# A change to a kernel

A Trainium2 kernel in raw Bass. Each change is traced through the code before it is run; then its result is given, and at the end why.

## The inputs

From the reference program:

~~~python
kernel_name = 'mk_prb_d1_jaxref_r8_8ea115'
_drawn_inputs = setup_inputs
def setup_inputs(seed: int=0):
    np.random.seed(seed)
    _w = jnp.asarray
    def _L0_attn_setup():
        import jax, jax.numpy as jnp
        import numpy as np
        N_EMBD = 128
        N_HEAD = 16
        HEAD_DIM = N_EMBD // N_HEAD
        LATENT_DIM = N_EMBD // 2
        B, T = (4, 256)
        key = jax.random.key(seed)
        ks = jax.random.split(key, 5)
        def init(k, fan_in, fan_out):
            bound = 1.0 / np.sqrt(fan_in)
            return jax.random.uniform(k, (fan_in, fan_out), jnp.float32, -bound, bound)
        return {'x': jax.random.normal(ks[0], (B, T, N_EMBD), jnp.float32), 'Wc_down': init(ks[1], N_EMBD, LATENT_DIM), 'Wq_up': init(ks[2], LATENT_DIM, N_EMBD), 'Wkv_up': init(ks[3], LATENT_DIM, 2 * HEAD_DIM), 'Wc_proj': init(ks[4], N_EMBD, N_EMBD)}
    _L0_attn_in = _L0_attn_setup()
    def _L0_ffn_setup():
        import jax, jax.numpy as jnp
        import numpy as np
        B, S, D, F, E, NS, K = (2, 128, 128, 512, 8, 8, 2)
        FS = F // NS
        key = jax.random.key(seed)
        ks = jax.random.split(key, 8)
        scale = 0.02
        return {'hidden_states': jax.random.normal(ks[0], (B, S, D), jnp.float32), 'gate_W': jax.random.normal(ks[1], (E, D), jnp.float32) * scale, 'w1_e': jax.random.normal(ks[2], (E, D, F), jnp.float32) * scale, 'w3_e': jax.random.normal(ks[3], (E, D, F), jnp.float32) * scale, 'w2_e': jax.random.normal(ks[4], (E, F, D), jnp.float32) * scale, 'w1_s': jax.random.normal(ks[5], (NS, D, FS), jnp.float32) * scale, 'w3_s': jax.random.normal(ks[6], (NS, D, FS), jnp.float32) * scale, 'w2_s': jax.random.normal(ks[7], (NS, FS, D), jnp.float32) * scale}
    _L0_ffn_in = _L0_ffn_setup()
    _d = {'L0_attn_x': _L0_attn_in['x'], 'L0_attn_Wc_down': _L0_attn_in['Wc_down'], 'L0_attn_Wq_up': _L0_attn_in['Wq_up'], 'L0_attn_Wkv_up': _L0_attn_in['Wkv_up'], 'L0_attn_Wc_proj': _L0_attn_in['Wc_proj'], 'L0_ffn_gate_W': _L0_ffn_in['gate_W'], 'L0_ffn_w1_e': _L0_ffn_in['w1_e'], 'L0_ffn_w3_e': _L0_ffn_in['w3_e'], 'L0_ffn_w2_e': _L0_ffn_in['w2_e'], 'L0_ffn_w1_s': _L0_ffn_in['w1_s'], 'L0_ffn_w3_s': _L0_ffn_in['w3_s'], 'L0_ffn_w2_s': _L0_ffn_in['w2_s']}
    _x0 = _d['L0_attn_x']
    _d['L0_attn_x'] = jax.random.normal(jax.random.fold_in(jax.random.key(seed), 1), (8, 512, 128), dtype=_x0.dtype)
    del _x0
    return _d
def setup_inputs(seed=0):
    import zlib
    import numpy as np
    out = dict(_drawn_inputs(seed))
    spreads = {}
    factors = {'L0_attn_Wc_down': 2.803,
     'L0_attn_Wq_up': 8.0,
     'L0_attn_Wkv_up': 2.872,
     'L0_attn_Wc_proj': 2.883,
     'L0_ffn_gate_W': 8.0,
     'L0_ffn_w1_e': 8.0,
     'L0_ffn_w3_e': 8.0,
     'L0_ffn_w2_e': 8.0,
     'L0_ffn_w1_s': 8.0,
     'L0_ffn_w3_s': 8.0,
     'L0_ffn_w2_s': 8.0}
    for name, (base, spread) in spreads.items():
        noise = np.random.default_rng([zlib.crc32(name.encode()), seed]).standard_normal(out[name].shape)
        drawn = base * np.exp(spread * noise) if base else spread * noise
        out[name] = jnp.asarray(drawn.astype(out[name].dtype))
    for name, factor in factors.items():
        out[name] = (out[name] * factor).astype(out[name].dtype)
    return out
~~~

## The kernel

This version passes the check below. Parts that the changes do not touch are left out, as marked.

~~~python
from contextlib import ExitStack
import concourse.bass as bass
from concourse import mybir
F32 = mybir.dt.float32
BF16 = mybir.dt.bfloat16
U32 = mybir.dt.uint32
I32 = mybir.dt.int32
ALU = mybir.AluOpType
ACT = mybir.ActivationFunctionType
AX = mybir.AxisListType
P = 128
D = 128
LAT = 64
HEADS, HD = 16, 8
GROUPS = 4
HG = HEADS // GROUPS
TB = 4
T = TB * P
B = 8
NT = B * TB
N = NT * P
EXPERTS, TOPK = 8, 2
# ... lines 23 to 29 left out
TILES = N * TOPK // P + EXPERTS
# ... lines 31 to 35 left out
PARTS = 3
MROW = 96
STACKED = MROW + PARTS
PAYLOAD = 3 + PARTS
PCOL = {0: 0, 1: 512, 3: 896, 2: 1024}
PCOLS = 1280
A_BANKS = [(3, 0, 1), (3, 1, 1), (3, 2, 1), (3, 3, 1), (2, 0, 1), (2, 1, 1), (2, 2, 1), (2, 3, 1),
# ... lines 43 to 55 stand in the diff
    at = []
    def put(time, *item):
        at.append((time, len(at), item))
# ... lines 59 to 62 left out
    for g in range(GROUPS):
# ... lines 64 to 68 left out
        for i in range(NB):
            put(start + pace["b"] + pace["group"] * i / NB, "b", g, i)
        put(start + pace["pv"], "pv", g)
# ... lines 72 to 78 stand in the diff
                pace["first"] + (pace["end"] - pace["first"]) * (n - early) / (units - early))
    for n in range(units):
# ... lines 81 to 85 left out
        if n:
            put(due(n) + 0.75 * span, "fin", n - 1)
# ... lines 88 to 108 stand in the diff
    return 0 if isinstance(b, int) and b == 0 else each * b + (first - each)
def sequences(eng, run):
    run(0, FIRST)
    with eng.Fori(1, B - 1) as b:
        run(b, MID)
# ... lines 114 to 124 stand in the diff
        def bank(name, shape):
            return ctx.enter_context(nc.psum_tensor(name, shape, F32))
# ... lines 127 to 139 stand in the diff
        w13_now = sb("w13_now", [P, 2, 2, F])
        w2_now = sb("w2_now", [P, 2, FC, D])
        wdown = sb("wdown", [P, P])
        wq = sb("wq", [P, P])
# ... lines 144 to 146 left out
        gwT = sb("gwT", [P, EXPERTS])
        ident = sb("ident", [P, P])
        ident16 = sb("ident16", [P, P], BF16)
        never = sb("never", [P, P], BF16)
        earlier = sb("earlier", [P, P], BF16)
        ones16 = sb("ones16", [P, P], BF16)
        count_i = sb("count_i", [P, P], I32)
        count_f = sb("count_f", [P, P])
        lane_i = sb("lane_i", [P, 1], I32)
# ... lines 156 to 158 left out
        minus_half = sb("minus_half", [P, NT])
        zeros = sb("zeros", [P, P])
        x_all = sb("x_all", [P, NT, D])
        xnT = sb("xnT", [P, N])
        stats = sb("stats", [P, NT, 6])
        meanvar = sb("meanvar", [P, NT, 2])
        vareps = sb("vareps", [P, NT])
        rstd = sb("rstd", [P, NT])
# ... lines 167 to 175 left out
        row_i = sb("row_i", [P, TOPK, NT], I32)
        col_f = sb("col_f", [P, TOPK, NT])
# ... lines 178 to 186 stand in the diff
        experts = sb("experts", [1, TILES], I32)
        ids_now = sb("ids_now", [P, PER], U32)
        gates_now = sb("gates_now", [P, PER])
        latT = sb("latT", [P, T])
        qparts = sb("qparts", [P, PARTS, T], BF16)
        qleft = sb("qleft", [P, T])
        qst = sb("qst", [P, HEADS, T], BF16)
        kleft = sb("kleft", [P, TB, HD])
        krows = sb("krows", [P, TB, P], BF16)
        kst = sb("kst", [P, T], BF16)
        vaug = sb("vaug", [P, TB, 32])
# ... lines 198 to 200 left out
        mT = sb("mT", [PARTS * HG, T], BF16)
        probT = sb("probT", [P, 2, HG, PCOLS])
        hraw = sb("hraw", [P, T])
        dinv = sb("dinv", [P, TB * HG])
        y = sb("y", [P, TB, D])
        yT = sb("yT", [P, T])
# ... lines 207 to 209 left out
        ga = sb("ga", [P, F])
# ... lines 211 to 217 stand in the diff
        room = [spare[:, N + NE * i:N + NE * (i + 1)] for i in range(14)]
        (lshift, lexp, probs, same, first, probs2, second, weight, cumul, rank, thresh, restart, picked,
# ... lines 220 to 225 left out
        xn_dram = nc.dram_tensor("xn_scratch", (N + P, D), F32, kind="Internal").ap()
        r_dram = nc.dram_tensor("routed_scratch", (N + P, D), F32, kind="Internal").ap()
        s_w = [sem(f"weights_loaded_{e}") for e in range(1 + EXPERTS)]
        s_small = sem("small_weights_loaded")
        s_zero = sem("buffers_zeroed")
        s_const = sem("constants_made")
        s_gwT = sem("gate_weights_turned")
        s_gwTs = sem("gate_weights_saved")
        s_xl = [sem(f"x_loaded_{c}") for c in range(B)]
        s_vareps = sem("variance_ready")
        s_rstd = sem("rstd_ready")
# ... lines 237 to 241 left out
        s_lread = sem("logits_read")
# ... lines 243 to 245 left out
        s_spare = sem("routing_done_with_room")
# ... lines 247 to 252 stand in the diff
        s_table = sem("table_ready")
# ... lines 254 to 263 stand in the diff
        s_mparts = sem("maxima_parts_ready")
        s_mT = sem("maxima_turned")
        s_mst = sem("maxima_stored")
        s_m = [sem(f"maxima_loaded_{g}") for g in range(GROUPS)]
        s_b = sem("b_scored")
        s_exp = sem("b_exped")
        s_pv = sem("heads_summed")
# ... lines 271 to 278 stand in the diff
        s_g = sem("g_ready")
# ... lines 280 to 290 left out
        s_res = sem("result_ready")
        s_rl = [sem(f"routed_rows_loaded_{k}") for k in range(2)]
        s_merged = sem("merged")
# ... lines 294 to 301 stand in the diff
            return PER * b - PER
        def staged(b, j):
# ... lines 304 to 311 stand in the diff
            x_tiles = x.rearrange("b (t p) d -> b p t d", p=P)
            out_tiles = out.rearrange("b (t p) d -> b p t d", p=P)
            for c in range(B):
                sp.dma_start(x_all[:, TB * c:TB * c + TB, :], x_tiles[c]).then_inc(s_xl[c], 16)
            sp.dma_start(gw[:], gate_W).then_inc(s_small, 16)
            sp.wait_ge(s_zero, 1)
            sp.dma_start(wdown[:, 0:LAT], Wc_down).then_inc(s_small, 16)
            sp.dma_start(wq[0:LAT, :], Wq_up).then_inc(s_small, 16)
            sp.dma_start(wkv[0:LAT, :], Wkv_up).then_inc(s_small, 16)
            sp.dma_start(wproj[:], Wc_proj).then_inc(s_small, 16)
            for c in range(B):
                sp.wait_ge(s_norm, c + 1)
                rows = xn_dram[c * T:(c + 1) * T, :].rearrange("(t p) d -> p t d", p=P)
                sp.dma_start(rows, xn[:, TB * c:TB * c + TB, :]).then_inc(s_xnst, 16)
# ... lines 326 to 376 left out
            def sequence(b, kind):
# ... lines 378 to 383 left out
                if kind == LAST:
                    sp.wait_ge(s_scat, 16 * (1 + TILES))
                    for c in range(B + 2):
                        if c < B:
                            if c >= 2:
                                sp.wait_ge(s_merged, c - 1)
                            rows = r_dram[c * T:(c + 1) * T, :].rearrange("(t p) d -> p t d", p=P)
                            sp.dma_start(rbuf[:, c % 2, :].rearrange("p (t d) -> p t d", d=D), rows).then_inc(s_rl[c % 2], 16)
                        if 2 <= c < B + 1:
                            sp.wait_ge(s_merged, c - 1)
                            sp.dma_start(out_tiles[c - 2], x_all[:, TB * (c - 2):TB * (c - 1), :]).then_inc(s_out, 16)
                    sp.wait_ge(s_res, B)
                    sp.dma_start(out_tiles[B - 1], x_all[:, TB * (B - 1):TB * B, :]).then_inc(s_out, 16)
            sequences(sp, sequence)
            sp.wait_ge(s_out, 16 * B)
        @block.tensor
        def _(pe):
            def transposes(of, eye, where, done):
                for t in range(TB):
                    last = nc.tensor.transpose(where(t), of(t), eye)
# ... lines 404 to 436 stand in the diff
                        scores_b(b, kind, item)
# ... lines 438 to 458 stand in the diff
                    if n < FC:
                        nc.tensor.matmul(gb[:], w1[:, 0, n * P:(n + 1) * P], xnT[:, bass.ds(b * T, T)], start=True,
# ... lines 461 to 466 left out
                elif what == "u":
                    n = item[1]
                    pe_wait(s_h, units(b) + n)
# ... lines 470 to 480 left out
                elif what == "fin":
# ... lines 482 to 490 left out
                    else:
# ... lines 492 to 496 left out
                        for c in range(FC):
                            last = nc.tensor.matmul(slotb[:, 0:D], hid[:, n % 2, c * P:(c + 1) * P], w2_now[:, j % 2, c, :],
                                                    start=(c == 0), stop=(c == FC - 1))
                        last.then_inc(s_fin, 1)
# ... lines 501 to 505 left out
                elif what == "slot":
                    i = item[1]
                    if i == 0:
                        pe.wait_ge(s_spare, 1)
# ... lines 510 to 517 stand in the diff
                for c in range(FC):
                    last = nc.tensor.matmul(o[:, c * P:(c + 1) * P], w13_now[:, j % 2, which, c * P:(c + 1) * P],
                                            xsT[:, j % 2, :], start=(c == 0), stop=True, skip_group_check=True)
                last.then_inc(done, 1)
# ... lines 522 to 526 left out
            def pe_wait(s, n):
                if not (isinstance(n, int) and n == 0):
                    pe.wait_ge(s, n)
            def scores_a(b, kind, item):
                _, g, i = item
                t, h0, n = A_BANKS[i]
                if (g, i) == (0, 0):
# ... lines 534 to 540 stand in the diff
                diagonal = o[:, 0:n * keys].rearrange("p (h s) -> p h s", h=n)[:, :, t * P:keys]
                nc.tensor.matmul(diagonal, ident16[:], never[:].unsqueeze(1).broadcast_to([P, n, P]), start=False,
                                 stop=True, skip_group_check=True).then_inc(s_a, 1)
            def scores_b(b, kind, item):
                _, g, i = item
# ... lines 546 to 552 stand in the diff
                        w = T - s * P
# ... lines 554 to 559 left out
                else:
                    eye = ident16[:].unsqueeze(1).broadcast_to([P, 2, P])
# ... lines 562 to 586 stand in the diff
                pe.wait_ge(s_norm, c + 1)
# ... lines 588 to 591 left out
                if c == 0:
                    pe.wait_ge(s_gwTs, 1)
                else:
                    logits(c - 1)
            logits(B - 1)
# ... lines 597 to 602 stand in the diff
        @block.scalar
        def _(act):
# ... lines 605 to 607 left out
            for c in range(B):
# ... lines 609 to 618 stand in the diff
                    act.wait_ge(s_lread, 1)
# ... lines 620 to 636 stand in the diff
                    act.wait_ge(s_b, B_ALL * b + NB * g + i + 1)
                    if i == 0:
                        if kind == FIRST and g == 0:
                            act.wait_ge(s_place, 1)
                            act.wait_ge(s_xnst, 16 * (B + 1))
                        if kind != FIRST or g >= 2:
                            act.wait_ge(s_pv, GROUPS * b + max(g - 1, 0))
# ... lines 644 to 661 stand in the diff
                elif what == "g":
# ... lines 663 to 667 left out
                elif what == "xs":
# ... lines 669 to 671 left out
                    nc.scalar.copy(xsT[:, j % 2, :], slotb[:, 0:P]).then_inc(s_xsT, 1)
                elif what == "fin" and item[1] >= FC:
# ... lines 674 to 676 left out
                    nc.scalar.activation(ys[:, j % 3, :], slotb[:, 0:D], ACT.Copy, scale=gates_now[:, j:j + 1]).then_inc(s_ys, 1)
# ... lines 678 to 682 left out
        def _(dve):
            count = {"local": 0, "base": 0}
            def link(ins):
                count["local"] += 1
# ... lines 687 to 693 stand in the diff
                return ap.rearrange("p (e t) -> p e t", e=EXPERTS)
            def spread(ap, n):
                return ap.unsqueeze(2).broadcast_to([ap.shape[0], ap.shape[1], n])
            def tt(o, a, c, op):
# ... lines 698 to 704 stand in the diff
                link(nc.vector.tensor_scalar(by_token(weight), count_f[:, 0:EXPERTS].unsqueeze(1).broadcast_to([P, NT, EXPERTS]),
# ... lines 706 to 719 left out
                tt(by_expert(mask16).rearrange("p e t -> p t e"), by_token(first), by_token(second), ALU.add).then_inc(s_mask, 1)
            def place():
# ... lines 722 to 761 left out
                link(nc.vector.tensor_copy(experts[:], experts_f[:]))
# ... lines 763 to 783 stand in the diff
                link(nc.vector.scalar_tensor_tensor(out=col[:, 0], in0=col[:, 1], scalar=float(P), in1=col[:, 0],
# ... lines 785 to 790 left out
                dve.sem_inc(s_table, 1)
            def do(b, kind, item):
                what = item[0]
                if what == "choose":
# ... lines 795 to 802 stand in the diff
                    dve.wait_ge(s_scat, 16 * (tiles(b) + 1))
                    n = SHARE[kind]
                    nc.vector.tensor_copy(ids_now[:, 0:n], ids[:, bass.ds(tiles(b), n)])
# ... lines 806 to 822 stand in the diff
                    nc.vector.tensor_copy(krows[:, :, 48:72], krows[:, :, 0:24]).then_inc(s_krows, 1)
                elif what == "a":
                    _, g, i = item
                    t, h0, n = A_BANKS[i]
# ... lines 827 to 833 stand in the diff
                    m = nmax[:, :, HG * g:HG * g + HG]
                    dve.wait_ge(s_amax, A_ALL * b + NA * (g + 1))
                    if kind != FIRST or g:
                        dve.wait_ge(s_mT, GROUPS * b + g)
# ... lines 838 to 840 left out
                    tt(mparts[:, :, 2, :], mleft[:], mparts[:, :, 1, :], ALU.subtract).then_inc(s_mparts, 1)
                elif what == "maxima":
                    g = item[1]
# ... lines 844 to 861 stand in the diff
                    if kind != FIRST or n:
# ... lines 863 to 875 left out
                elif what == "merge":
                    c = item[1]
                    dve.wait_ge(s_rl[c % 2], 16 * (c // 2 + 1))
                    rows = x_all[:, TB * c:TB * c + TB, :].rearrange("p t d -> p (t d)")
                    tt(rows, rows, rbuf[:, c % 2, :], ALU.add).then_inc(s_merged, 1)
                elif what == "out":
                    filled(b, kind, item)
# ... lines 883 to 900 stand in the diff
                link(last)
                for t in range(TB * c, TB * c + TB):
                    last = nc.vector.bn_aggr(meanvar[:, t, :], stats[:, t, :])
# ... lines 904 to 917 stand in the diff
            link(nc.vector.tensor_scalar(pad_row[:], lane[:], float(PAD), None, ALU.add))
            link(nc.vector.tensor_scalar(pad_minus[:], pad_row[:], -1.0, None, ALU.mult))
            links["ahead"] = count["local"]
# ... lines 921 to 951 stand in the diff
            def gather(b, j):
                nc.gpsimd.indirect_dma_start(xs[:, j % 3, :], None, xn_dram,
# ... lines 954 to 963 stand in the diff
                    pool.wait_ge(s_ids, b)
                    pool.sem_inc(s_apart, 1)
                    for j in range(3):
                        gather(b, j)
                elif what == "xs":
                    j = item[1] - FC
                    if j + 3 < SHARE[kind]:
                        pool.wait_ge(s_xsT, tiles(b) + j + 1)
                        pool.sem_inc(s_apart, 1)
                        gather(b, j + 3)
                elif what == "fin" and item[1] >= FC:
                    j = item[1] - FC
                    pool.wait_ge(s_ys, tiles(b) + j + 2)
                    pool.sem_inc(s_apart, 1)
# ... lines 978 to 1004 left out
~~~

## The check

Each version is built for the chip and then run in the instruction-level simulator with its race detector on. The run must end, and the outputs must be finite and agree with the reference within bounds. A version can fail by a data race, a semaphore race, a deadlock, NaN or inf, wrong values, a read of memory that it has not written, or a refusal by the build. The simulator fills memory that was never written with NaN and refuses most reads of bytes that still belong to an earlier tile.

## Change 1, to the kernel above

~~~diff
--- before.py
+++ after.py
@@ -43,13 +43,14 @@
            (1, 0, 2), (1, 2, 2), (0, 0, 4)]
 B_BANKS = [(h, 1, (0,)) for h in range(HG)] + [(h, 1, (1, 3)) for h in range(HG)] + [(0, 2, (2,)), (2, 2, (2,))]
 NA, NB = len(A_BANKS), len(B_BANKS)
-RING = 2
+RING = 4
+DEEP = 3
 A_ALL, B_ALL = GROUPS * NA, GROUPS * NB
 FIRST, MID, LAST = "first", "middle", "last"
 SHARE = {FIRST: 0, MID: PER, LAST: REST}
 UNITS = {kind: FC + SHARE[kind] for kind in SHARE}
-PACE = {FIRST: dict(first=14, group=13, turn=14.5, b=20.5, pv=35, heads=37.5, early=3, end=96),
-        MID: dict(first=11, group=13, turn=14.5, b=20.5, pv=35, heads=37.5, early=4, end=92),
+PACE = {FIRST: dict(first=14, group=13, turn=14.5, b=20.5, pv=35, heads=37.5, early=3, end=90),
+        MID: dict(first=11, group=12, turn=13.5, b=19.5, pv=33.5, heads=36, early=4, end=94),
         LAST: dict(first=11, group=11, turn=12.5, b=18.5, pv=31, heads=33.5, early=4, end=66)}
 def plan(kind):
     pace = PACE[kind]
@@ -72,7 +73,8 @@
         put(start + pace["heads"], "heads", g)
     last = pace["first"] + pace["group"] * (GROUPS - 1) + pace["heads"]
     put(last + 2, "turn")
-    put(max(last + 4, pace["end"] - 0.5), "project")
+    put(last + 4, "project")
+    put(last + 6.5, "out")
     units, early = UNITS[kind], pace["early"]
     def due(n):
         return (pace["first"] * n / early if n <= early else
@@ -88,21 +90,23 @@
         put(due(n) + 0.8 * span, "mul", n)
     put(due(units) - 0.6, "fin", units - 1)
     if kind == FIRST:
-        put(11, "choose")
-        put(12, "prefix")
-        put(13, "place")
+        put(0, "choose")
+        put(8, "prefix")
+        put(8.1, "place")
         for i in range(NT):
-            put(16 + 2.3 * i, "slot", i)
-        put(92, "table")
+            put(12 + 2.2 * i, "hot", i)
+            put(12 + 2.2 * (i + 1.5), "slot", i)
+        put(88, "table")
     else:
         put(5, "ids")
     if kind == LAST:
         for c in range(B):
             put(pace["end"] + 3 + c, "merge", c)
-    put(200, "out")
     return [item for _, _, item in sorted(at)]
-def uses_misc(item):
+def in_turn(item):
     return item[0] in ("latent", "query", "keys", "kstack", "maxima", "heads", "turn", "out")
+def in_ring(item):
+    return item[0] in ("a", "b", "pv") or in_turn(item)
 def places(items, wanted):
     return {item: n for n, item in enumerate(i for i in items if wanted(i))}
 def before(b, first, each):
@@ -114,11 +118,11 @@
     run(B - 1, LAST)
 def build(nc, x, Wc_down, Wq_up, Wkv_up, Wc_proj, gate_W, w1_e, w3_e, w2_e, w1_s, w3_s, w2_s, out):
     items = {kind: plan(kind) for kind in (FIRST, MID, LAST)}
-    misc_at = {kind: places(items[kind], uses_misc) for kind in items}
-    MISC_FIRST, MISC_MID = len(misc_at[FIRST]), len(misc_at[MID])
-    ring_items = {kind: [i for i in items[kind] if i[0] in ("a", "b")] for kind in items}
-    ring_at = {kind: {item: n for n, item in enumerate(ring_items[kind])} for kind in items}
-    assert (A_ALL + B_ALL) % RING == 0
+    turn_at = {kind: places(items[kind], in_turn) for kind in items}
+    TURNS = len(turn_at[MID])
+    ring_items = {kind: [i for i in items[kind] if in_ring(i)] for kind in items}
+    ring_at = {kind: places(items[kind], in_ring) for kind in items}
+    assert ring_items[FIRST][-RING:] == ring_items[MID][-RING:]
     with ExitStack() as ctx:
         def sb(name, shape, dt=F32):
             return ctx.enter_context(nc.sbuf_tensor(name, shape, dt))
@@ -127,13 +131,10 @@
         def sem(name):
             return ctx.enter_context(nc.semaphore(name))
         ring = bank("ring", [P, RING, 512])
-        pvb = bank("pvb", [P, 512])
         gb = bank("gb", [P, 512])
         ub = bank("ub", [P, 512])
         acc = bank("acc", [P, 512])
-        misc = bank("misc", [P, 512])
         slotb = bank("slotb", [P, 512])
-        misc16 = misc[:].bitcast(BF16)
         w13 = sb("w13", [P, 1 + EXPERTS, 2, F])
         w1, w3 = w13[:, :, 0, :], w13[:, :, 1, :]
         w2 = sb("w2", [P, 1 + EXPERTS, FC, D])
@@ -178,9 +179,9 @@
         row_f = sb("row_f", [P, TOPK, NT])
         gate_f = sb("gate_f", [P, TOPK, NT])
         payload = sb("payload", [P, TOPK, NT, PAYLOAD], BF16)
-        row_hot = sb("row_hot", [P, 2, TOPK, P], BF16)
-        col_hot = sb("col_hot", [P, 2, TOPK, TILES], BF16)
-        loaded = sb("loaded", [P, 2, TOPK, PAYLOAD, TILES], BF16)
+        row_hot = sb("row_hot", [P, DEEP, TOPK, P], BF16)
+        col_hot = sb("col_hot", [P, DEEP, TOPK, TILES], BF16)
+        loaded = sb("loaded", [P, DEEP, TOPK, PAYLOAD, TILES], BF16)
         ids = sb("ids", [P, TILES], U32)
         gates = sb("gates", [P, TILES])
         experts_f = sb("experts_f", [1, TILES])
@@ -211,7 +212,8 @@
         hid = sb("hid", [P, 2, F])
         ys = sb("ys", [P, 3, D])
         accs = sb("accs", [P, T])
-        rbuf = sb("rbuf", [P, 2, TB * D])
+        found_room = sb("found", [P, PAYLOAD * TILES])
+        rbuf = loaded[:].rearrange("p i k c n -> p (i k c n)").bitcast(F32)[:, 0:2 * TB * D].rearrange("p (k f) -> p k f", k=2)
         spare = probT[:].rearrange("p a h c -> p (a h c)")
         xn = spare[:, 0:N].rearrange("p (t d) -> p t d", d=D)
         NE = NT * EXPERTS
@@ -247,6 +249,7 @@
         s_place = sem("places_ready")
         s_hot = sem("one_hot_tiles_ready")
         s_made0 = sem("constants_begun")
+        s_ident = sem("identity_made")
         s_made = sem("slot_operands_made_vector")
         s_madep = sem("slot_operands_made_pool")
         s_slot = sem("slots_added")
@@ -254,10 +257,12 @@
         s_ids = sem("ids_ready")
         s_lat = sem("latent_ready")
         s_q1 = sem("query_first_part")
+        s_qread = sem("query_read")
         s_q = sem("query_parts_ready")
         s_qst0 = sem("query_parts_stored")
         s_qst = sem("query_stack_loaded")
         s_krows = sem("key_rows_ready")
+        s_kread = sem("keys_read")
         s_kst = sem("key_stack_ready")
         s_a = sem("a_scored")
         s_amax = sem("a_maxed")
@@ -271,8 +276,7 @@
         s_hraw = sem("heads_saved")
         s_y = sem("heads_normed")
         s_yT = sem("yT_ready")
-        s_misc = sem("misc_filled")
-        s_free = sem("misc_read")
+        s_misc = sem("turned_or_product_in_ring")
         s_xs = [sem(f"slot_rows_gathered_{k}") for k in range(3)]
         s_xt = sem("slot_rows_turning")
         s_xsT = sem("slot_rows_turned")
@@ -294,8 +298,8 @@
         s_out = sem("result_stored")
         s_dve = sem("vector_step")
         s_apart = sem("waits_carried")
-        def misc_use(b, kind, item):
-            return before(b, MISC_FIRST, MISC_MID) + misc_at[kind][item]
+        def turns(b, kind, item):
+            return TURNS * b + turn_at[kind][item] + 1
         def units(b):
             return before(b, UNITS[FIRST], UNITS[MID])
         def tiles(b):
@@ -304,8 +308,17 @@
             return 16 * (((PER + 1 - j % 2) // 2) * (b - 1) + j // 2 + 1)
         def gathered(b, j):
             return 16 * (((PER + 2 - j % 3) // 3) * (b - 1) + j // 3 + 1)
-        def scores_out(kind, item):
+        def bank_of(kind, item):
             return ring[:, ring_at[kind][item] % RING, :]
+        def bank16(kind, item):
+            return bank_of(kind, item).bitcast(BF16)
+        def read(b, item):
+            what, g = item[0], item[1] if len(item) > 1 else 0
+            return {"latent": (s_lat, b + 1), "query": (s_qread, b + 1), "keys": (s_kread, b + 1),
+                    "kstack": (s_kst, b + 1), "maxima": (s_mT, GROUPS * b + g + 1), "heads": (s_y, GROUPS * b + g + 1),
+                    "turn": (s_yT, b + 1), "out": (s_res, b + 1), "pv": (s_hraw, GROUPS * b + g + 1),
+                    "a": (s_amax, A_ALL * b + NA * g + item[-1] + 1 if what == "a" else 0),
+                    "b": (s_exp, B_ALL * b + NB * g + item[-1] + 1 if what == "b" else 0)}[what]
         block = ctx.enter_context(nc.Block())
         @block.sync
         def _(sp):
@@ -404,33 +417,28 @@
                 last.then_inc(done, 1)
             def do(b, kind, item):
                 what = item[0]
-                if uses_misc(item):
-                    n = misc_use(b, kind, item)
-                    if item != ("latent",) or kind != FIRST:
-                        pe.wait_ge(s_free, n)
+                if in_ring(item):
+                    k = ring_at[kind][item]
+                    o = bank_of(kind, item)
+                    if k >= RING:
+                        pe.wait_ge(*read(b, ring_items[kind][k - RING]))
+                    elif kind != FIRST:
+                        past = [n for n in range(len(ring_items[MID])) if n % RING == k][-1]
+                        pe.wait_ge(*read(b - 1, ring_items[MID][past]))
                 if what == "latent":
-                    nc.tensor.matmul(misc[:], wdown[:], xnT[:, bass.ds(b * T, T)], start=True, stop=True).then_inc(s_misc, 1)
+                    nc.tensor.matmul(o, wdown[:], xnT[:, bass.ds(b * T, T)], start=True, stop=True).then_inc(s_misc, 1)
                 elif what == "query":
                     pe.wait_ge(s_lat, b + 1)
-                    nc.tensor.matmul(misc[:], wq[:], latT[:], start=True, stop=True).then_inc(s_misc, 1)
+                    nc.tensor.matmul(o, wq[:], latT[:], start=True, stop=True).then_inc(s_misc, 1)
                 elif what == "keys":
                     for t in range(TB):
-                        last = nc.tensor.matmul(misc[:, t * 2 * HD:(t + 1) * 2 * HD], latT[:, t * P:(t + 1) * P],
+                        last = nc.tensor.matmul(o[:, t * 2 * HD:(t + 1) * 2 * HD], latT[:, t * P:(t + 1) * P],
                                                 wkv[:], start=(t == 0), stop=True, skip_group_check=True)
                     last.then_inc(s_misc, 1)
                 elif what == "kstack":
                     pe.wait_ge(s_krows, b + 1)
-                    transposes(lambda t: krows[:, t, :], ident16[:], lambda t: misc16[:, t * P:(t + 1) * P], s_misc)
+                    transposes(lambda t: krows[:, t, :], ident16[:], lambda t: bank16(kind, item)[:, t * P:(t + 1) * P], s_misc)
                 elif what in ("a", "b"):
-                    k = ring_at[kind][item]
-                    past = ring_items[kind][k - RING]
-                    if k < RING:
-                        if kind != FIRST:
-                            pe.wait_ge(s_exp, B_ALL * b)
-                    elif past[0] == "a":
-                        pe.wait_ge(s_amax, A_ALL * b + NA * past[1] + past[2] + 1)
-                    else:
-                        pe.wait_ge(s_exp, B_ALL * b + NB * past[1] + past[2] + 1)
                     if what == "a":
                         scores_a(b, kind, item)
                     else:
@@ -438,21 +446,21 @@
                 elif what == "maxima":
                     pe.wait_ge(s_mparts, GROUPS * b + item[1] + 1)
                     transposes(lambda t: mparts[:, t].rearrange("p i h -> p (i h)"), ident16[:],
-                               lambda t: misc16[0:PARTS * HG, t * P:(t + 1) * P], s_misc)
+                               lambda t: bank16(kind, item)[0:PARTS * HG, t * P:(t + 1) * P], s_misc)
                 elif what == "pv":
-                    pv(b, kind, item[1])
+                    pv(b, item[1], o)
                 elif what == "heads":
                     pe.wait_ge(s_hraw, GROUPS * b + item[1] + 1)
-                    transposes(lambda t: hraw[:, t * P:(t + 1) * P], ident[:], lambda t: misc[:, t * P:(t + 1) * P], s_misc)
+                    transposes(lambda t: hraw[:, t * P:(t + 1) * P], ident[:], lambda t: o[:, t * P:(t + 1) * P], s_misc)
                 elif what == "turn":
                     pe.wait_ge(s_y, GROUPS * (b + 1))
-                    transposes(lambda t: y[:, t, :], ident[:], lambda t: misc[:, t * P:(t + 1) * P], s_misc)
+                    transposes(lambda t: y[:, t, :], ident[:], lambda t: o[:, t * P:(t + 1) * P], s_misc)
                 elif what == "project":
                     pe.wait_ge(s_yT, b + 1)
                     nc.tensor.matmul(acc[:], wproj[:], yT[:], start=False, stop=True, skip_group_check=True).then_inc(s_accfull, 1)
                 elif what == "out":
                     pe.wait_ge(s_accs, b + 1)
-                    transposes(lambda t: accs[:, t * P:(t + 1) * P], ident[:], lambda t: misc[:, t * P:(t + 1) * P], s_misc)
+                    transposes(lambda t: accs[:, t * P:(t + 1) * P], ident[:], lambda t: o[:, t * P:(t + 1) * P], s_misc)
                 elif what == "g":
                     n = item[1]
                     pe_wait(s_gfree, units(b) + n)
@@ -510,8 +518,8 @@
                     pe.wait_ge(s_made, i + 1)
                     pe.wait_ge(s_madep, i + 1)
                     for k in range(TOPK):
-                        ins = nc.tensor.matmul(slotb[:, 0:PAYLOAD * TILES], row_hot[:, i % 2, k, :],
-                                               loaded[:, i % 2, k].rearrange("p c n -> p (c n)"),
+                        ins = nc.tensor.matmul(slotb[:, 0:PAYLOAD * TILES], row_hot[:, i % DEEP, k, :],
+                                               loaded[:, i % DEEP, k].rearrange("p c n -> p (c n)"),
                                                start=(i == 0 and k == 0), stop=(i == NT - 1 and k == TOPK - 1))
                     ins.then_inc(s_slot, 1)
             def expert_product(o, which, j, done):
@@ -534,7 +542,7 @@
                     pe.wait_ge(s_qst, 16 * PARTS * PARTS * (b + 1))
                     pe.wait_ge(s_kst, b + 1)
                 keys = (t + 1) * P
-                o = scores_out(kind, item)
+                o = bank_of(kind, item)
                 for h in range(n):
                     nc.tensor.matmul(o[:, h * keys:(h + 1) * keys], qst[0:MROW, HG * g + h0 + h, t * P:(t + 1) * P],
                                      kst[0:MROW, 0:keys], start=(h == 0), stop=False, skip_group_check=True)
@@ -546,7 +554,7 @@
                 h0, n, key_tiles = B_BANKS[i]
                 if i == 0:
                     pe.wait_ge(s_m[g], 16 * (b + 1))
-                o = scores_out(kind, item)
+                o = bank_of(kind, item)
                 col = 0
                 for h in range(h0, h0 + n):
                     for s in key_tiles:
@@ -562,25 +570,22 @@
                     diagonal = (o.rearrange("p (c w) -> p c w", w=P)[:, 0:4:3, :] if n == 1 else
                                 o.rearrange("p (n c) -> p n c", n=2)[:, :, 0:P])
                 nc.tensor.matmul(diagonal, never[:], eye, start=False, stop=True, skip_group_check=True).then_inc(s_b, 1)
-            def pv(b, kind, g):
+            def pv(b, g, o):
                 pe.wait_ge(s_exp, B_ALL * b + NB * (g + 1))
-                if kind == FIRST and g == 0:
-                    pe.wait_ge(s_lread, 1)
-                pe_wait(s_hraw, GROUPS * b + g)
                 for s in range(TB):
                     for h in range(HG):
                         c = PCOL[s]
-                        last = nc.tensor.matmul(pvb[32 * h:32 * h + 32, s * P:T], vaug[:, s, :],
+                        last = nc.tensor.matmul(o[32 * h:32 * h + 32, s * P:T], vaug[:, s, :],
                                                 probT[:, g % 2, h, c:c + T - s * P], start=(s == 0),
                                                 stop=(s == TB - 1), skip_group_check=True)
                 last.then_inc(s_pv, 1)
-            pe.wait_ge(s_const, 1)
+            pe.wait_ge(s_ident, 1)
             pe.wait_ge(s_small, 16 * 5)
             nc.tensor.transpose(acc[:, 0:EXPERTS], gw[:], ident[0:EXPERTS, 0:EXPERTS]).then_inc(s_gwT, 1)
             def logits(c):
                 pe.wait_ge(s_xnT, c + 1)
                 for t in range(TB * c, TB * c + TB):
-                    last = nc.tensor.matmul(pvb[:, t * EXPERTS:(t + 1) * EXPERTS], xnT[:, t * P:(t + 1) * P], gwT[:],
+                    last = nc.tensor.matmul(slotb[:, t * EXPERTS:(t + 1) * EXPERTS], xnT[:, t * P:(t + 1) * P], gwT[:],
                                             start=(t == 0), stop=True, skip_group_check=True)
                 last.then_inc(s_logits, 1)
             for c in range(B):
@@ -597,6 +602,7 @@
             def sequence(b, kind):
                 if kind == FIRST:
                     pe.wait_ge(s_w[0], 48)
+                    pe.wait_ge(s_const, 1)
                 for item in items[kind]:
                     do(b, kind, item)
             sequences(pe, sequence)
@@ -609,10 +615,7 @@
                 act.wait_ge(s_turn, c + 1)
                 nc.scalar.copy(xnT[:, c * T:(c + 1) * T], (gb, ub)[c % 2][:]).then_inc(s_xnT, 1)
             def filled(b, kind, item):
-                act.wait_ge(s_misc, misc_use(b, kind, item) + 1)
-            def drained(s, n):
-                act.wait_ge(s, n)
-                act.sem_inc(s_free, 1)
+                act.wait_ge(s_misc, turns(b, kind, item))
             def do(b, kind, item):
                 what = item[0]
                 if what == "choose":
@@ -620,17 +623,15 @@
                     nc.scalar.activation(lexp, lshift, ACT.Exp).then_inc(s_lexp, 1)
                 elif what == "latent":
                     filled(b, kind, item)
-                    nc.scalar.copy(latT[:], misc[:]).then_inc(s_lat, 1)
-                    drained(s_lat, b + 1)
+                    nc.scalar.copy(latT[:], bank_of(kind, item)).then_inc(s_lat, 1)
                 elif what == "query":
                     filled(b, kind, item)
                     if kind != FIRST:
                         act.wait_ge(s_qst0, 16 * b)
-                    nc.scalar.copy(qparts[:, 0, :], misc[:]).then_inc(s_q1, 1)
+                    nc.scalar.copy(qparts[:, 0, :], bank_of(kind, item)).then_inc(s_q1, 1)
                 elif what == "kstack":
                     filled(b, kind, item)
-                    nc.scalar.copy(kst[:], misc16[:, 0:T]).then_inc(s_kst, 1)
-                    drained(s_kst, b + 1)
+                    nc.scalar.copy(kst[:], bank16(kind, item)[:, 0:T]).then_inc(s_kst, 1)
                 elif what == "b":
                     _, g, i = item
                     h0, n, key_tiles = B_BANKS[i]
@@ -644,18 +645,17 @@
                     c = PCOL[key_tiles[0]]
                     w = sum(T - s * P for s in key_tiles)
                     nc.scalar.activation(probT[:, g % 2, h0:h0 + n, c:c + w],
-                                         scores_out(kind, item).rearrange("p (h c) -> p h c", h=n), ACT.Exp,
+                                         bank_of(kind, item).rearrange("p (h c) -> p h c", h=n), ACT.Exp,
                                          scale=SCALE).then_inc(s_exp, 1)
                 elif what == "pv":
                     g = item[1]
                     act.wait_ge(s_pv, GROUPS * b + g + 1)
                     if g:
-                        act.wait_ge(s_misc, misc_use(b, kind, ("heads", g - 1)) + 1)
-                    nc.scalar.copy(hraw[:], pvb[:]).then_inc(s_hraw, 1)
+                        act.wait_ge(s_misc, turns(b, kind, ("heads", g - 1)))
+                    nc.scalar.copy(hraw[:], bank_of(kind, item)).then_inc(s_hraw, 1)
                 elif what == "turn":
                     filled(b, kind, item)
-                    nc.scalar.copy(yT[:], misc[:]).then_inc(s_yT, 1)
-                    drained(s_yT, b + 1)
+                    nc.scalar.copy(yT[:], bank_of(kind, item)).then_inc(s_yT, 1)
                 elif what == "out":
                     act.wait_ge(s_accfull, b + 1)
                     nc.scalar.copy(accs[:], acc[:]).then_inc(s_accs, 1)
@@ -687,7 +687,7 @@
                 ins.then_inc(s_dve, 1)
                 dve.wait_ge(s_dve, count["base"] + count["local"])
             def filled(b, kind, item):
-                dve.wait_ge(s_misc, misc_use(b, kind, item) + 1)
+                dve.wait_ge(s_misc, turns(b, kind, item))
             def by_token(ap):
                 return ap.rearrange("p (t e) -> p t e", e=EXPERTS)
             def by_expert(ap):
@@ -698,7 +698,7 @@
                 return nc.vector.tensor_tensor(o, a, c, op)
             def choose():
                 dve.wait_ge(s_logits, B)
-                logits = by_token(pvb[:, 0:NE])
+                logits = by_token(slotb[:, 0:NE])
                 link(nc.vector.tensor_reduce(lmax[:], logits, AX.X, ALU.max))
                 link(tt(by_token(lshift), logits, spread(lmax[:], EXPERTS), ALU.subtract))
                 dve.sem_inc(s_lread, 1)
@@ -763,21 +763,21 @@
                 dve.sem_inc(s_place, 1)
             def spread_lane(n):
                 return lane[:].broadcast_to([P, n])
-            def slot(i):
-                if i >= 2:
-                    dve.wait_ge(s_slot, i - 1)
+            def hot(i):
+                if i >= DEEP:
+                    dve.wait_ge(s_slot, i - DEEP + 1)
                 for k in range(TOPK):
-                    nc.vector.tensor_scalar(row_hot[:, i % 2, k, :], count_f[:], row_f[:, k, i:i + 1], None, ALU.is_equal)
+                    nc.vector.tensor_scalar(row_hot[:, i % DEEP, k, :], count_f[:], row_f[:, k, i:i + 1], None, ALU.is_equal)
                 for k in range(TOPK):
-                    ins = nc.vector.tensor_scalar(col_hot[:, i % 2, k, :], count_f[:, 0:TILES], col_f[:, k, i:i + 1], None,
+                    ins = nc.vector.tensor_scalar(col_hot[:, i % DEEP, k, :], count_f[:, 0:TILES], col_f[:, k, i:i + 1], None,
                                                   ALU.is_equal)
                 link(ins)
                 dve.sem_inc(s_hot, 1)
-                tt(loaded[:, i % 2, 0], col_hot[:, i % 2, 0, :].unsqueeze(1).broadcast_to([P, PAYLOAD, TILES]),
+                tt(loaded[:, i % DEEP, 0], col_hot[:, i % DEEP, 0, :].unsqueeze(1).broadcast_to([P, PAYLOAD, TILES]),
                    spread(payload[:, 0, i, :], TILES), ALU.mult).then_inc(s_made, 1)
             def table():
                 dve.wait_ge(s_slot, NT)
-                found = rbuf[:].rearrange("p a f -> p (a f)")[:, 0:PAYLOAD * TILES]
+                found = found_room[:]
                 link(nc.vector.tensor_copy(found, slotb[:, 0:PAYLOAD * TILES]))
                 dve.sem_inc(s_ys, 1)
                 col = found.rearrange("p (c n) -> p c n", c=PAYLOAD)
@@ -795,8 +795,8 @@
                     choose()
                 elif what == "place":
                     place()
-                elif what == "slot":
-                    slot(item[1])
+                elif what == "hot":
+                    hot(item[1])
                 elif what == "table":
                     table()
                 elif what == "ids":
@@ -806,17 +806,17 @@
                     nc.vector.tensor_copy(gates_now[:, 0:n], gates[:, bass.ds(tiles(b), n)]).then_inc(s_ids, 1)
                 elif what == "query":
                     dve.wait_ge(s_q1, b + 1)
-                    link(tt(qleft[:], misc[:], qparts[:, 0, :], ALU.subtract))
-                    dve.sem_inc(s_free, 1)
+                    link(tt(qleft[:], bank_of(kind, item), qparts[:, 0, :], ALU.subtract))
+                    dve.sem_inc(s_qread, 1)
                     link(nc.vector.tensor_copy(qparts[:, 1, :], qleft[:]))
                     tt(qparts[:, 2, :], qleft[:], qparts[:, 1, :], ALU.subtract).then_inc(s_q, 1)
                 elif what == "keys":
                     filled(b, kind, item)
-                    kv = misc[:, 0:TB * 2 * HD].rearrange("p (t e) -> p t e", t=TB)
+                    kv = bank_of(kind, item)[:, 0:TB * 2 * HD].rearrange("p (t e) -> p t e", t=TB)
                     nc.vector.tensor_copy(vaug[:, :, 0:HD], kv[:, :, HD:2 * HD])
                     link(nc.vector.tensor_copy(krows[:, :, 0:HD], kv[:, :, 0:HD]))
                     link(tt(kleft[:], kv[:, :, 0:HD], krows[:, :, 0:HD], ALU.subtract))
-                    dve.sem_inc(s_free, 1)
+                    dve.sem_inc(s_kread, 1)
                     link(nc.vector.tensor_copy(krows[:, :, HD:2 * HD], kleft[:]))
                     link(tt(krows[:, :, 2 * HD:3 * HD], kleft[:], krows[:, :, HD:2 * HD], ALU.subtract))
                     nc.vector.tensor_copy(krows[:, :, 24:48], krows[:, :, 0:24])
@@ -827,7 +827,7 @@
                     dve.wait_ge(s_a, A_ALL * b + NA * g + i + 1)
                     keys = (t + 1) * P
                     nc.vector.tensor_reduce(nmax[:, t, HG * g + h0:HG * g + h0 + n],
-                                            scores_out(kind, item)[:, 0:n * keys].rearrange("p (h s) -> p h s", h=n), AX.X,
+                                            bank_of(kind, item)[:, 0:n * keys].rearrange("p (h s) -> p h s", h=n), AX.X,
                                             ALU.max, negate=True).then_inc(s_amax, 1)
                 elif what == "split":
                     g = item[1]
@@ -844,18 +844,16 @@
                     filled(b, kind, item)
                     if kind != FIRST or g:
                         dve.wait_ge(s_mst, 16 * (GROUPS * b + g))
-                    link(nc.vector.tensor_copy(mT[:], misc16[0:PARTS * HG, 0:T]))
-                    dve.sem_inc(s_free, 1)
+                    link(nc.vector.tensor_copy(mT[:], bank16(kind, item)[0:PARTS * HG, 0:T]))
                     dve.sem_inc(s_mT, 1)
                 elif what == "heads":
                     g = item[1]
                     filled(b, kind, item)
-                    sums = misc[:].rearrange("p (n r) -> p n r", r=32)
+                    sums = bank_of(kind, item).rearrange("p (n r) -> p n r", r=32)
                     link(nc.vector.reciprocal(dinv[:], sums[:, :, HD]))
                     inverse = dinv[:].rearrange("p (t h) -> p t h", t=TB).unsqueeze(3).broadcast_to([P, TB, HG, HD])
                     link(tt(y[:, :, 32 * g:32 * g + 32].rearrange("p t (h d) -> p t h d", d=HD),
                             sums[:, :, 0:HD].rearrange("p (t h) d -> p t h d", t=TB), inverse, ALU.mult))
-                    dve.sem_inc(s_free, 1)
                     dve.sem_inc(s_y, 1)
                 elif what == "u":
                     n = item[1]
@@ -883,18 +881,16 @@
                     rows = x_all[:, bass.ds(b * TB, TB), :].rearrange("p t d -> p (t d)")
                     if kind == LAST:
                         dve.wait_ge(s_merged, B)
-                    tt(rows, rows, misc[:], ALU.add).then_inc(s_res, 1)
-                    dve.wait_ge(s_res, b + 1)
-                    dve.sem_inc(s_free, 1)
+                    tt(rows, rows, bank_of(kind, item), ALU.add).then_inc(s_res, 1)
             def sequence(b, kind):
                 count["base"] = before(b, links[FIRST], links[MID]) + links["ahead"]
                 count["local"] = 0
                 for item in items[kind]:
                     do(b, kind, item)
                 assert count["local"] == links[kind], (kind, count["local"])
-            each = {"choose": 17, "place": 29, "slot": 1, "table": 7, "query": 2, "keys": 4, "split": 3, "maxima": 1, "heads": 2}
+            each = {"choose": 17, "place": 29, "hot": 1, "table": 7, "query": 2, "keys": 4, "split": 3, "maxima": 1, "heads": 2}
             links = {kind: sum(each.get(i[0], 0) for i in items[kind]) for kind in items}
-            for c in range(B):
+            def moments(c):
                 dve.wait_ge(s_xl[c], 16)
                 for t in range(TB * c, TB * c + TB):
                     last = nc.vector.bn_stats(stats[:, t, :], x_all[:, t, :])
@@ -904,14 +900,20 @@
                 link(last)
                 nc.vector.tensor_scalar(vareps[:, TB * c:TB * c + TB], meanvar[:, TB * c:TB * c + TB, 1], EPS, None,
                                         ALU.add).then_inc(s_vareps, 1)
-            dve.wait_ge(s_gwT, 1)
-            nc.vector.tensor_copy(gwT[:], acc[:, 0:EXPERTS]).then_inc(s_gwTs, 1)
-            for c in range(B):
-                dve.wait_ge(s_rstd, c // 4 + 1)
+            def norm(c):
+                dve.wait_ge(s_rstd, c // 2 + 1)
                 for t in range(TB * c, TB * c + TB):
                     last = nc.vector.tensor_scalar(xn[:, t, :], x_all[:, t, :], meanvar[:, t, 0:1], rstd[:, t:t + 1],
                                                    ALU.subtract, ALU.mult)
                 last.then_inc(s_norm, 1)
+            for c in range(B + 2):
+                if c < B:
+                    moments(c)
+                if c == 4:
+                    dve.wait_ge(s_gwT, 1)
+                    nc.vector.tensor_copy(gwT[:], acc[:, 0:EXPERTS]).then_inc(s_gwTs, 1)
+                if c >= 2:
+                    norm(c - 2)
             dve.wait_ge(s_const, 1)
             nc.vector.tensor_copy(count_f[:], count_i[:])
             link(nc.vector.tensor_copy(lane[:], lane_i[:]))
@@ -921,31 +923,37 @@
             sequences(dve, sequence)
         @block.gpsimd
         def _(pool):
+            nc.gpsimd.memset(minus_half[:], -0.5)
+            nc.gpsimd.memset(ident[:], 0.0).then_inc(s_made0, 1)
             for t in (wdown, wq, wkv, zeros):
                 last = nc.gpsimd.memset(t[:], 0.0)
             last.then_inc(s_zero, 1)
-            for t in (ident, never, krows, vaug):
-                nc.gpsimd.memset(t[:], 0.0)
-            nc.gpsimd.memset(earlier[:], 1.0)
-            nc.gpsimd.memset(ones16[:], 1.0)
-            nc.gpsimd.memset(minus_half[:], -0.5)
-            nc.gpsimd.iota(count_i[:], pattern=[[1, P]], base=0, channel_multiplier=0)
-            nc.gpsimd.iota(lane_i[:], pattern=[[0, 1]], base=0, channel_multiplier=1).then_inc(s_made0, 1)
             pool.wait_ge(s_made0, 1)
             nc.gpsimd.affine_select(out=ident[:], in_=ident[:], compare_op=ALU.not_equal, fill=1.0, base=0,
-                                    pattern=[[-1, P]], channel_multiplier=1)
+                                    pattern=[[-1, P]], channel_multiplier=1).then_inc(s_ident, 1)
+            def power(c):
+                pool.wait_ge(s_vareps, c + 2)
+                both = slice(TB * c, TB * (c + 2))
+                nc.gpsimd.tensor_tensor(rstd[:, both], vareps[:, both], minus_half[:, both], ALU.pow).then_inc(s_rstd, 1)
+            power(0)
+            for t in (never, krows, vaug):
+                nc.gpsimd.memset(t[:], 0.0)
+            power(2)
+            nc.gpsimd.memset(earlier[:], 1.0)
+            nc.gpsimd.memset(ones16[:], 1.0).then_inc(s_made0, 1)
+            power(4)
+            nc.gpsimd.iota(count_i[:], pattern=[[1, P]], base=0, channel_multiplier=0)
+            nc.gpsimd.iota(lane_i[:], pattern=[[0, 1]], base=0, channel_multiplier=1)
+            power(6)
+            pool.wait_ge(s_made0, 2)
             nc.gpsimd.affine_select(out=never[:], in_=never[:], compare_op=ALU.is_ge, fill=NEVER, base=0,
                                     pattern=[[-1, P]], channel_multiplier=1)
             nc.gpsimd.affine_select(out=earlier[:], in_=earlier[:], compare_op=ALU.is_gt, fill=0.0, base=0,
                                     pattern=[[1, P]], channel_multiplier=-1)
             nc.gpsimd.memset(krows[:, :, MROW:STACKED], 1.0)
-            nc.gpsimd.memset(vaug[:, :, HD:HD + 1], 1.0).then_inc(s_made0, 1)
-            pool.wait_ge(s_made0, 2)
+            nc.gpsimd.memset(vaug[:, :, HD:HD + 1], 1.0)
+            pool.wait_ge(s_ident, 1)
             nc.gpsimd.tensor_copy(ident16[:], ident[:]).then_inc(s_const, 1)
-            for h in range(2):
-                pool.wait_ge(s_vareps, 4 * (h + 1))
-                half = slice(h * NT // 2, (h + 1) * NT // 2)
-                nc.gpsimd.tensor_tensor(rstd[:, half], vareps[:, half], minus_half[:, half], ALU.pow).then_inc(s_rstd, 1)
             nc.gpsimd.memset(qst[:].rearrange("p h t -> p (h t)").bitcast(F32), 0.0).then_inc(s_zero, 1)
             rows = r_dram.rearrange("(p r) d -> p r d", p=P)
             pool.dma_start(rows, zeros[:].unsqueeze(1).broadcast_to([P, (N + P) // P, P])).then_inc(s_scat, 16)
@@ -954,10 +962,10 @@
                                              bass.IndirectOffsetOnAxis(ids_now[:, j:j + 1], 0)).then_inc(s_xs[j % 3], 16)
             def do(b, kind, item):
                 what = item[0]
-                if what == "slot":
+                if what == "hot":
                     i = item[1]
                     pool.wait_ge(s_hot, i + 1)
-                    nc.gpsimd.tensor_tensor(loaded[:, i % 2, 1], col_hot[:, i % 2, 1, :].unsqueeze(1).broadcast_to([P, PAYLOAD, TILES]),
+                    nc.gpsimd.tensor_tensor(loaded[:, i % DEEP, 1], col_hot[:, i % DEEP, 1, :].unsqueeze(1).broadcast_to([P, PAYLOAD, TILES]),
                                             payload[:, 1, i, :].unsqueeze(2).broadcast_to([P, PAYLOAD, TILES]),
                                             ALU.mult).then_inc(s_madep, 1)
                 elif what == "ids":
~~~

### Trace

1. The diff in order.
 - Constants: `RING` 2→4, `DEEP = 3`, new pace times.
 - Plan: "project" and "out" move right after the last heads; "choose" 0, "prefix" 8, "place" 8.1; "hot" is split from "slot".
 - PSUM: `pvb` and `misc` go; ring takes a, b, pv and all turned items.
 - SBUF: `row_hot`, `col_hot`, `loaded` go three deep; `found` is new; `rbuf` becomes a view of `loaded`.
 - Semaphores: `s_ident`, `s_qread`, `s_kread` are new, `s_free` goes. `read` names each ring item's reader.
 - PE: one ring wait replaces the misc, ring and pvb waits; logits go to `slotb`.
 - ACT, DVE: operands become `bank_of`; "out" loses its trailing wait.
 - DVE prologue: moments and norms interleave, with `s_rstd` in quarters.
 - Pool prologue is reordered.

2. PSUM space. Ring is 4 banks, plus `gb`, `ub`, `acc`, `slotb`: 8 banks of 2 KiB, the whole PSUM. Before it was 2+6=8. It fits.

3. SBUF growth. N=4096, TILES=72, PAYLOAD=6. `loaded` 6912→10368 B, `row_hot` +512, `col_hot` +288, `found` 1728, `rbuf` −4096: net +1888 B. The total cannot be formed from printed lines. As fp32, `loaded` has 2592 elements and `rbuf` takes 1024: in bounds.

4. Do ring banks line up across sequences? A_BANKS has 11 entries, B_BANKS 10. Items: 44 a, 40 b, 4 pv, and 14 in turn (4 setup, 4 maxima, 4 heads, turn, out): 102 per kind. Each sequence restarts at bank 0, and 102%4=2, so the old assertion of divisibility would not serve; `past = [n ... if n % RING == k][-1]` picks by bank instead: k=0→100, 1→101, 2→98, 3→99. FIRST ends with pv3 at 88, heads3 90.5, turn 92.5, out 97 (b3 ends at 85.2). MID: 80.5, 83, 85, 89.5, with b3 ending 77.3. The last four agree, so the new assertion holds. `TURNS` is 14 in each kind, so `TURNS * b + turn_at + 1` counts correctly.

5. Does each entry of `read` signal the last reader?
 - query: ACT copies, `s_q1`; DVE waits for that, reads, links, then `dve.sem_inc(s_qread, 1)`. Both reads are done.
 - keys: three DVE reads, the last linked before `s_kread`. The unlinked `vaug` copy is ahead of two linked ones on the strict FIFO queue.
 - maxima and heads: `s_mT`, `s_y` follow the links. latent, kstack, turn, pv, b: the ACT copy's own increment. a: `s_amax`. out: `s_res` on the add.
 Middle trip, b=3: latent waits for turn of b=2, `s_yT` ≥ 3; query for `s_res` ≥ 3; keys for `s_hraw` ≥ 12; kstack for `s_y` ≥ 12. All exact.

6. Can the ring wait deadlock? Item k waits for the reader of k−4. Every engine walks one plan, so the reader is held only by earlier items. Same-item waits: PE "out" needs `s_accs`, which ACT issues after `s_accfull` from "project", without `filled`. ACT pv g waits for heads g−1 (MID: 12·(g−1)+36 against 12g+33.5: earlier by 9.5). ACT's b of g=2 needs pv 0: 33.5 against 43.5. LAST: merges at 69 to 76 hold DVE until all scatters land; the last fin is at 65.4, ahead of them in the plan. No cycle.

7. Is "project" with `start=False` still after the last fin into `acc`? FIRST: fin 3 at 89.4, project 94.5. MID: early=4=FC, so fin 3 comes soon after 11; project 87. LAST: 81.5. Later MID fins use `slotb`. PE stands at "out" until `s_accs`, so the next sequence's `acc` writes follow ACT's read.

8. Stale accumulate bits in mixed banks? a starts with `start=(h == 0)`; pv has `start=(s == 0)` over columns 0:512 in each of four quadrants; keys has start at t=0. By the Trainium skill's PSUM page, first_mm clears bank × quadrants written, which these cover. Flags of b stand in left-out lines. bf16 transposes write unit-step runs of 128, the legal pairing.

9. Logits in `slotb`. Pre-loop work uses `gb`, `ub`, `acc`, so nothing else is there. Choose links its reads before `s_lread`; slot 0 waits for `s_made` ≥ 1, later on DVE. The prefix lines are left out; DVE's `s_mask` increment comes after the logits reads. The pv wait on `s_lread` guarded `pvb`, which is gone.

10. Three-deep slots. `hot(i)` waits `s_slot` ≥ i−2: i=3 needs 1, i.e. slot 0, the last user of index 0; i=31 needs 29, slot 28, 28%3=1=31%3. In the plan slot 28 is at 76.9, hot 31 at 80.2. Slot 31 is 83.5, table 88. Pool reads `col_hot` after `s_hot`; slot waits `s_madep`, so reuse follows. `each` has hot: 1, matching one link.

11. `rbuf` over `loaded`: SP waits `s_scat` ≥ 16·73 first, which follows gathers on table ids, which follow `s_slot` ≥ 32. The last matmul reads of `loaded` are over. `found` has its own writer before its reads.

12. Pool prologue. `minus_half` precedes the `ident` memset, and `pool.wait_ge(s_made0, 1)` precedes `power`. `s_made0` ≥ 2 comes from `ones16`, after never, krows, vaug and earlier. Would Pool cores overrun? The Trainium skill's GPSIMD page says consecutive Pool instructions are no barrier between cores; here each core rereads its own partitions and the waits stand anyway. `ident16` waits `s_ident`. `s_const` comes after iotas and column memsets, each core having worked them in order.

13. DVE prologue. norm(0) comes after moments(2) and needs `s_rstd` 1, `s_vareps` 2: set. norm(6) at c=8 needs power(6), `s_vareps` 8: set. At c=4 `s_gwT` needs only `s_ident` and weights; PE's wait for `s_gwTs` follows norm(0). No cycle. PE waits `s_const` before using `ident16`, `never`.

14. Removed wait after "out": do merges read an unfinished `x_all` row? Merge 6 in LAST follows many linked DVE instructions; the add of b=6 is ahead of them in FIFO order. Merge 7 precedes the LAST add, which waits `s_merged` ≥ 8.

15. Forecast: no fault found. The riskiest new access is the first four ring writes of a new sequence, with 102 not a multiple of 4; `pe.wait_ge(*read(b - 1, ring_items[MID][past]))` closes it. Left-out lines and SBUF total leave some doubt.

Verdict before the run: it passes the check (chance of passing: 83 in 100).

### Result

The version passed the check.

## Why change 1 passed

A near version failed with a data race:

~~~text
RaceCondition: Single-core race (core 0)
READ(minus_half) without proper synchronization with prior op WRITE(minus_half) which is Pool instruction #6, but this READ is only synchronized with Pool instructions through #5.
Prior Instruction I-5533 :  PL Memset out=[dt.float32@minus_half_set:[[32, 128], [1, 32]]] mode=Const constant=3204448256 
Current Instruction I-5543 :  PL TensorTensor wait:S[variance_ready]>=2 out=[dt.float32@rstd_set:[[32, 128], [1, 8]]] in=[dt.float32@vareps_set:[[32, 128], [1, 8]], dt.float32@minus_half_set:[[32, 128], [1, 8]]] op=AluOpType.pow  update:S[rstd_ready]++1
~~~

From that version to this one:

~~~diff
--- before.py
+++ after.py
@@ -924,6 +924,6 @@
         @block.gpsimd
         def _(pool):
+            nc.gpsimd.memset(minus_half[:], -0.5)
             nc.gpsimd.memset(ident[:], 0.0).then_inc(s_made0, 1)
-            nc.gpsimd.memset(minus_half[:], -0.5)
             for t in (wdown, wq, wkv, zeros):
                 last = nc.gpsimd.memset(t[:], 0.0)
~~~

The easiest break is in the Pool prologue. `power(0)` now reads `minus_half` early, and the only wait on Pool's own work ahead of it is `pool.wait_ge(s_made0, 1)`. That count comes from the `ident` memset, so the wait covers Pool instructions up to that memset and no further. In this version `nc.gpsimd.memset(minus_half[:], -0.5)` stands ahead of `nc.gpsimd.memset(ident[:], 0.0).then_inc(s_made0, 1)`, so the wait covers it.

The near version had the two lines the other way round. Its message names the pair: I-5533, the memset of `minus_half`, is Pool instruction #6, while I-5543, the `TensorTensor` pow, is "only synchronized with Pool instructions through #5". The wait `variance_ready>=2` orders the read with Vector work, not with the Pool memset of `minus_half`.

The rule behind the message: a Pool read needs a wait whose count covers the earlier Pool write of the same bytes, or an explicit drain between them. In the kernel before the change, the `minus_half` memset preceded the `iota` that incremented `s_made0`, and `pool.wait_ge(s_made0, 2)` stood before the pow.

On the chip, write and read both span 128 partitions from the same start, so each core would reread what it wrote itself; harm there looks unlikely, not run.

The trace in hindsight. The forecast was right. Step 12 decided the point that the near version broke: "`minus_half` precedes the `ident` memset", with the `s_made0` wait ahead of `power`.

Step 3 is false. "`loaded` 6912→10368 B" should be 3456→5184 B, "net +1888 B" should be +160 B, and "As fp32, `loaded` has 2592 elements" should be 1296. The 1024 that `rbuf` takes still fit.

Steps 8 and 9 leaned on left-out lines (flags of b, the prefix, the transposes). The pass settles those doubts and the SBUF total for the build and simulator. Step 15 ranked the ring's first writes as riskiest; the ring waits held too.

To carry over. When a Pool prologue is reordered so that a constant is read sooner, check that its memset stands at or before the instruction whose increment the reader's wait counts.
